# A change to a kernel

A Trainium2 kernel in Tile for eight cores. Each change is traced through the code before it is run; then its result is given, and at the end why.

## The inputs

From the reference program:

~~~python
kernel_name = 'mk_conv_seq_d2_conv_nchw256_258f44'
~~~

The reference program's inputs, by name, type and shape, before any split over the cores:

~~~text
x: bfloat16 [4, 256, 64, 64]
L0_conv_theta_w: bfloat16 [128, 256]
L0_conv_theta_b: bfloat16 [128]
L0_conv_phi_w: bfloat16 [128, 256]
L0_conv_phi_b: bfloat16 [128]
L0_conv_g_w: bfloat16 [128, 256]
L0_conv_g_b: bfloat16 [128]
L0_conv_w_w: bfloat16 [256, 128]
L0_conv_w_b: bfloat16 [256]
L0_conv_gamma: bfloat16 [256]
L0_conv_beta: bfloat16 [256]
L1_conv_theta_w: bfloat16 [32, 256]
L1_conv_theta_b: bfloat16 [32]
L1_conv_phi_w: bfloat16 [32, 256]
L1_conv_phi_b: bfloat16 [32]
L1_conv_g_w: bfloat16 [128, 256]
L1_conv_g_b: bfloat16 [128]
L1_conv_out_w: bfloat16 [256, 128]
L1_conv_out_b: bfloat16 [256]
L1_conv_gamma: bfloat16 [1]
~~~

## The kernel

This version passes the check below.

~~~python
from concourse import mybir
import concourse.bass as bass
from concourse.libnrt import logical_to_physical_core_id, PhysicalAddress, get_dma_mask_from_physical
AF = mybir.ActivationFunctionType
ALU = mybir.AluOpType
AX = mybir.AxisListType
BF = mybir.dt.bfloat16
F32 = mybir.dt.float32
NCH = 8
CW = 256
HALF = 2048.0
FULL = 4096.0
SHIFT = 45.0
def input_shard_spec():
    return {"x": (("core_a", "core_b"), None, "hbm", None)}
def _route(arm, dst_rank):
    r = arm.logical % 8
    base = arm.logical - r
    node = base + dst_rank
    dst = PhysicalAddress.from_phys(logical_to_physical_core_id(node % 128, node // 128, trn_type="TRN2"))
    mask = get_dma_mask_from_physical(arm.pa.phys, dst.phys)
    return dst, mask
def kernel(tc, ins, outs):
    nc = tc.nc
    with tc.sbuf_pool(name="sb", bufs=1) as pool, tc.psum_pool(name="ps", bufs=1) as pp:
        with tc.manual_schedule():
            _body(tc, nc, ins, outs, pool, pp)
def _body(tc, nc, ins, outs, pool, pp):
    out = outs[0]
    def T(shape, dt, name):
        return pool.tile(shape, dt, name=name)
    turn = {}
    def P(tag, shape, dt=F32):
        base, n, step = {"E": (0, 4, 1), "S": (0, 2, 2), "C": (4, 2, 1), "D": (6, 2, 1), "X": (0, 4, 1)}[tag]
        i = turn.get(tag, 0)
        turn[tag] = i + 1
        off = (base + (i % n) * step) * 2048
        return pp.tile(shape, dt, offset=off, bufs=1, name="ps_" + tag)
    def B(bank, shape, dt=F32):
        return pp.tile(shape, dt, offset=bank * 2048, bufs=1, name=f"ps_{bank}")
    V, A, G_, PE, SP = nc.vector, nc.scalar, nc.gpsimd, nc.tensor, nc.sync
    xx = T([128, 2, 2048], BF, "xx")
    xin = ins["x"][0].rearrange("(k p) a b -> p k (a b)", p=128)
    A.dma_start(out=xx[:, :, 256:512], in_=xin[:, :, 256:512])
    for lo, hi in ((0, 256), (512, 1024), (1024, 1536), (1536, 2048)):
        SP.dma_start(out=xx[:, :, lo:hi], in_=xin[:, :, lo:hi])
    wnat = T([128, 3, 256], BF, "wnat")
    for i, nm in enumerate(["phi", "g", "theta"]):
        SP.dma_start(out=wnat[:, i, :], in_=ins[f"L0_conv_{nm}_w"][:, :])
    wonat = T([128, 2, 128], BF, "wonat")
    SP.dma_start(out=wonat[:], in_=ins["L0_conv_w_w"].rearrange("(h p) i -> p h i", p=128))
    g1nat = T([128, 256], BF, "g1nat")
    SP.dma_start(out=g1nat[:], in_=ins["L1_conv_g_w"][:, :])
    ownat = T([128, 2, 128], BF, "ownat")
    SP.dma_start(out=ownat[:], in_=ins["L1_conv_out_w"].rearrange("(h p) i -> p h i", p=128))
    pid = SP.partition_id()
    A.preload_act_table_set("natural_log_exp_and_others")
    rowb = T([1, 2, 128], BF, "rowb")
    A.dma_start(out=rowb[:, 0, :], in_=ins["L0_conv_phi_b"].rearrange("(o c) -> o c", o=1))
    A.dma_start(out=rowb[:, 1, :], in_=ins["L0_conv_g_b"].rearrange("(o c) -> o c", o=1))
    ident = T([128, 128], BF, "ident")
    idf = T([128, 128], BF, "idf")
    V.memset(idf[:], 0.0)
    G_.affine_select(out=ident[:], in_=idf[:], compare_op=ALU.not_equal, fill=1.0, base=0,
                     pattern=[[-1, 128]], channel_multiplier=1)
    epsc = T([128, 1], F32, "epsc")
    V.memset(epsc[:], 1e-5)
    rowf = T([1, 2, 128], F32, "rowf")
    V.memset(rowf[:], 0.0)
    shf = T([128, 1], F32, "shf")
    V.memset(shf[:], -SHIFT)
    XT = T([128, 16, 257], BF, "XT")
    V.memset(XT[:, :, 256:257], 1.0)
    ones = T([128, 1], F32, "ones")
    V.memset(ones[:], 1.0)
    w1nat = T([96, 2, 256], BF, "w1nat")
    G_.memset(w1nat[:], 0.0)
    colb = T([128, 9], BF, "colb")
    tb1 = T([128, 1], BF, "tb1")
    G_.memset(tb1[:], 0.0)
    for i, nm in enumerate(["theta", "phi"]):
        for e in range(2):
            G_.dma_start(out=w1nat[64 * e:64 * e + 32, i, :], in_=ins[f"L1_conv_{nm}_w"][:, :])
    G_.dma_start(out=colb[:, 0:1], in_=ins["L0_conv_theta_b"].rearrange("(c o) -> c o", o=1))
    G_.dma_start(out=colb[:, 1:3], in_=ins["L0_conv_gamma"].rearrange("(h c) -> c h", h=2), allow_slow_non_contiguous=True)
    G_.dma_start(out=colb[:, 8:9], in_=ins["L1_conv_gamma"].rearrange("(o c) -> o c", o=1).broadcast_to([128, 1]))
    G_.dma_start(out=colb[:, 3:5], in_=ins["L0_conv_beta"].rearrange("(h c) -> c h", h=2), allow_slow_non_contiguous=True)
    G_.dma_start(out=colb[:, 5:6], in_=ins["L1_conv_g_b"].rearrange("(c o) -> c o", o=1))
    G_.dma_start(out=colb[:, 6:8], in_=ins["L1_conv_out_b"].rearrange("(h c) -> c h", h=2), allow_slow_non_contiguous=True)
    G_.dma_start(out=tb1[0:32, :], in_=ins["L1_conv_theta_b"].rearrange("(c o) -> c o", o=1))
    G_.dma_start(out=tb1[64:96, :], in_=ins["L1_conv_theta_b"].rearrange("(c o) -> c o", o=1))
    colf = T([128, 9], F32, "colf")
    tb1f = T([128, 1], F32, "tb1f")
    gT = T([128, 4, 132], BF, "gT")
    NM = T([128, 2, 97], BF, "NM")
    gamf = colf[:, 8:9]
    G_.tensor_scalar(rowf[:, 0, :], rowb[:, 0, :], HALF, None, ALU.mult)
    G_.memset(gT[:, :, 128:132], 1.0)
    G_.tensor_copy(colf[:], colb[:])
    G_.tensor_copy(tb1f[:], tb1[:])
    kt_rx = T([128, 128], BF, "kt_rx")
    st_rx = T([128, 8, 4], F32, "st_rx")
    phi_rx = T([96, 512], BF, "phi_rx")
    g_rx = T([128, 4, 132], BF, "g_rx")
    ok_rx = T([128, 8, 1], F32, "ok_rx")
    orx = [T([128, 8, 2, CW], BF, f"orx{k}") for k in range(NCH)]
    orx2 = [T([128, 8, 2, CW], BF, f"orx2_{k}") for k in range(NCH)]
    shared = [kt_rx, st_rx, phi_rx, g_rx, ok_rx] + orx + orx2
    with tc.collective(replica_groups=[list(range(8))], shared_outs=[s[:] for s in shared], sems=6 + 2 * NCH) as cc:
        def pair_send(dst_ap, src_ap, sem):
            for arm in tc.SwitchCoreId([mybir.EngineType.Pool], n=256):
                dst, mask = _route(arm, (arm.logical % 8) ^ 1)
                cc.remote_dma(dst_ap, src_ap, remote_sem=cc.sems[sem], pid=dst.pnc, routing_id=dst.rid,
                              dma_engine_mask=mask)
                cc.wait_inc(cc.sems[sem], bin(mask).count("1"), acquire=[dst_ap])
        def ctile(shape, dt=F32):
            return P("C", shape, dt)
        def dtile(shape, dt=F32):
            return P("D", shape, dt)
        def stile(shape, dt=F32):
            return P("S", shape, dt)
        def etile(shape, dt=F32):
            return P("E", shape, dt)
        wu = dtile([128, 128], BF)
        for _ in range(16):
            PE.transpose(wu[:], ident[:], ident[:])
        WT = T([128, 2, 384], BF, "WT")
        WoT = T([128, 256], BF, "WoT")
        outT = T([128, 256], BF, "outT")
        W1T = T([128, 2, 320], BF, "W1T")
        GG = []
        def xpose(q):
            ta = P("X", [128, 3, 256], BF)
            tb = P("X", [128, 1, 256], BF)
            for i in range(4):
                for k in range(2):
                    nt = q * 4 + i
                    dst = ta[:, i, k * 128:(k + 1) * 128] if i < 3 else tb[:, 0, k * 128:(k + 1) * 128]
                    PE.transpose(dst, xx[:, k, nt * 128:(nt + 1) * 128], ident[:])
            V.tensor_copy(XT[:, q * 4:q * 4 + 3, 0:256], ta[:])
            A.activation(out=XT[:, q * 4 + 3:q * 4 + 4, 0:256], in_=tb[:], func=AF.Copy)
        def gram(q):
            if q == 0:
                GG.append(ctile([128, 512]))
                GG.append(ctile([128, 512]))
            for i in range(4):
                nt = q * 4 + i
                PE.matmul(GG[0][:, 0:257], lhsT=XT[:, nt, 0:128], rhs=XT[:, nt, :], start=(nt == 0), stop=(nt == 15))
                PE.matmul(GG[1][:, 0:129], lhsT=XT[:, nt, 128:256], rhs=XT[:, nt, 128:257], start=(nt == 0), stop=(nt == 15))
        xpose(0)
        xpose(1)
        gram(0)
        xpose(2)
        gram(1)
        xpose(3)
        for k in range(2):
            wp = dtile([128, 3, 128], BF)
            for i in range(3):
                PE.transpose(wp[:, i, :], wnat[:, i, k * 128:(k + 1) * 128], ident[:])
            A.activation(out=WT[:, k, :], in_=wp[:].rearrange("p a b -> p (a b)"), func=AF.Copy)
        gram(2)
        wp = dtile([128, 2, 128], BF)
        for h in range(2):
            PE.transpose(wp[:, h, :], wonat[:, h, :], ident[:])
        A.activation(out=WoT[:], in_=wp[:].rearrange("p a b -> p (a b)"), func=AF.Copy)
        gram(3)
        G = T([128, 257], BF, "G")
        Gb = T([128, 257], BF, "Gb")
        G10 = T([128, 128], BF, "G10")
        A.activation(out=Gb[:, 128:257], in_=GG[1][:, 0:129], func=AF.Copy)
        V.tensor_copy(G[:], GG[0][:, 0:257])
        th0 = T([128, 2048], BF, "th0")
        thps = {}
        def theta0(q, ks=(0, 1)):
            if 0 in ks:
                thps[q] = etile([128, 512])
            tp = thps[q]
            for k in ks:
                PE.matmul(tp[:], lhsT=WT[:, k, 256:384], rhs=xx[:, k, q * 512:(q + 1) * 512], start=(k == 0), stop=(k == 1))
        def theta0_evac(q):
            A.activation(out=th0[:, q * 512:(q + 1) * 512], in_=thps[q][:], func=AF.Copy)
        scol = [G[:, 256:257], Gb[:, 256:257]]
        gblk = [[G[:, 0:128], G10[:]], [G[:, 128:256], Gb[:, 128:256]]]
        theta0(0)
        gtr = dtile([128, 128], BF)
        PE.transpose(gtr[:], G[:, 128:256], ident[:])
        A.activation(out=G10[:], in_=gtr[:], func=AF.Copy)
        theta0_evac(0)
        U = T([128, 2, 128], BF, "U")
        Uth = T([128, 2, 128], BF, "Uth")
        Up = dtile([128, 2, 128])
        def u_mm(dst, m, k, col):
            PE.matmul(dst[:, m, :], lhsT=gblk[m][k], rhs=WT[:, k, col:col + 128], start=(k == 0), stop=(k == 1))
        vps = ctile([1, 256])
        for k in range(2):
            PE.matmul(vps[:], lhsT=scol[k], rhs=WT[:, k, 0:256], start=(k == 0), stop=(k == 1))
        u_mm(Up, 1, 0, 0)
        u_mm(Up, 1, 1, 0)
        u_mm(Up, 0, 0, 0)
        u_mm(Up, 0, 1, 0)
        v2 = T([1, 256], BF, "v2")
        V.tensor_tensor(v2[:], vps[:], rowf[:].rearrange("p a b -> p (a b)"), ALU.add)
        A.activation(out=U[:], in_=Up[:], func=AF.Copy)
        theta0(1)
        theta0_evac(1)
        ktp = ctile([128, 128])
        for k in range(2):
            PE.matmul(ktp[:], lhsT=WT[:, k, 128:256], rhs=U[:, k, :], start=(k == 0), stop=False)
        PE.matmul(ktp[:], lhsT=rowb[:, 1, :], rhs=v2[:, 0:128], start=False, stop=False)
        PE.matmul(ktp[:], lhsT=v2[:, 128:256], rhs=rowb[:, 0, :], start=False, stop=True)
        KT = T([128, 128], BF, "KT")
        V.tensor_scalar(KT[:], ktp[:], 1.0 / FULL, None, ALU.mult)
        pair_send(kt_rx[:], KT[:], 0)
        vtp = ctile([1, 128])
        for k in range(2):
            PE.matmul(vtp[:], lhsT=scol[k], rhs=WT[:, k, 256:384], start=(k == 0), stop=(k == 1))
        Ut = dtile([128, 2, 128])
        for m in range(2):
            for k in range(2):
                u_mm(Ut, m, k, 256)
        A.activation(out=Uth[:], in_=Ut[:], func=AF.Copy)
        vtn = T([1, 128], BF, "vtn")
        vth = T([1, 128], BF, "vth")
        V.tensor_scalar(vtn[:], vtp[:], -1.0 / HALF, None, ALU.mult)
        V.tensor_copy(vth[:], vtp[:])
        mps = ctile([128, 1])
        for k in range(2):
            PE.matmul(mps[:], lhsT=WT[:, k, 256:384], rhs=scol[k], start=(k == 0), stop=(k == 1))
        muc = T([128, 1], BF, "muc")
        V.scalar_tensor_tensor(muc[:], mps[:], 1.0 / HALF, colf[:, 0:1], ALU.mult, ALU.add)
        Pps = dtile([128, 256])
        PE.matmul(Pps[:], lhsT=KT[:], rhs=WoT[:], start=True, stop=False)
        theta0(2)
        theta0_evac(2)
        theta0(3)
        theta0_evac(3)
        ttp = ctile([128, 128])
        for k in range(2):
            PE.matmul(ttp[:], lhsT=WT[:, k, 256:384], rhs=Uth[:, k, :], start=(k == 0), stop=False)
        PE.matmul(ttp[:], lhsT=vth[:], rhs=vtn[:], start=False, stop=True)
        Tc = T([128, 128], BF, "Tc")
        V.tensor_scalar(Tc[:], ttp[:], 1.0 / (8.0 * HALF), None, ALU.mult)
        def w1(k):
            wp = ctile([128, 320], BF)
            for i in range(2):
                PE.transpose(wp[:, i * 224:i * 224 + 96], w1nat[:, i, k * 128:(k + 1) * 128], ident[0:96, 0:96])
            PE.transpose(wp[:, 96:224], g1nat[:, k * 128:(k + 1) * 128], ident[:])
            V.tensor_copy(W1T[:, k, :], wp[:])
        w1(0)
        w1(1)
        phps = []
        gps = {}
        def phi_first(q):
            phps.append(etile([128, 512]))
            for k in range(2):
                PE.matmul(phps[q][0:96, :], lhsT=W1T[:, k, 224:320], rhs=xx[:, k, q * 512:(q + 1) * 512], start=(k == 0), stop=False)
        def g_first(q, bank):
            gps[q] = B(bank, [128, 512])
            for k in range(2):
                PE.matmul(gps[q][:], lhsT=W1T[:, k, 96:224], rhs=xx[:, k, q * 512:(q + 1) * 512], start=(k == 0), stop=False)
        phi_first(0)
        PE.matmul(Pps[:], lhsT=kt_rx[:], rhs=WoT[:], start=False, stop=True)
        Pb = T([128, 256], BF, "Pb")
        V.tensor_copy(Pb[:], Pps[:])
        PTps = dtile([128, 2, 128])
        for h in range(2):
            PE.matmul(PTps[:, h, :], lhsT=WoT[:, h * 128:(h + 1) * 128], rhs=KT[:], start=True, stop=False)
            PE.matmul(PTps[:, h, :], lhsT=WoT[:, h * 128:(h + 1) * 128], rhs=kt_rx[:], start=False, stop=True)
        PT = T([128, 2, 128], BF, "PT")
        A.activation(out=PT[:], in_=PTps[:], func=AF.Copy)
        phi_first(1)
        mub = ctile([128, 4])
        for h in range(2):
            PE.matmul(mub[:, h:h + 1], lhsT=Pb[:, h * 128:(h + 1) * 128], rhs=muc[:], start=True, stop=True)
            PE.matmul(mub[:, 2 + h:3 + h], lhsT=Pb[:, h * 128:(h + 1) * 128], rhs=colb[:, 0:1], start=True, stop=True)
        tpp = dtile([128, 2, 128])
        for h in range(2):
            PE.matmul(tpp[:, h, :], lhsT=Pb[:, h * 128:(h + 1) * 128], rhs=Tc[:], start=True, stop=True)
        phi_first(2)
        stat = T([128, 4], F32, "stat")
        mub_s = T([128, 2], F32, "mub_s")
        ptbs = T([128, 2], F32, "ptbs")
        A.activation(out=mub_s[:], in_=mub[:, 0:2], func=AF.Square, scale=0.3535533905932738)
        A.activation(out=stat[:, 2:4], in_=mub[:, 0:2], func=AF.Copy, scale=0.125)
        A.activation(out=ptbs[:], in_=mub[:, 2:4], func=AF.Copy)
        scr = T([128, 128], BF, "scr")
        qc = T([128, 2], F32, "qc")
        for h in range(2):
            V.scalar_tensor_tensor(scr[:], tpp[:, h, :], 1.0, PT[:, h, :], ALU.mult, ALU.mult, accum_out=qc[:, h:h + 1])
        V.tensor_tensor(stat[:, 0:2], qc[:], mub_s[:], ALU.add)
        inc = cc.remote_dma_broadcast_einops(st_rx[:], stat[:], remote_sem=cc.sems[1], repeat="R p f -> S p R f")
        cc.wait_inc(cc.sems[1], inc, acquire=[st_rx[:]])
        wp = B(7, [128, 2, 128], BF)
        for h in range(2):
            PE.transpose(wp[:, h, :], ownat[:, h, :], ident[:])
        phi_first(3)
        g_first(0, 4)
        g_first(1, 5)
        g_first(2, 6)
        bs = T([128, 4], F32, "bs")
        V.tensor_reduce(bs[:], st_rx[:].rearrange("p r f -> p f r"), axis=AX.X, op=ALU.add)
        nms = T([128, 2], F32, "nms")
        V.scalar_tensor_tensor(nms[:], bs[:, 2:4], -1.0, bs[:, 2:4], ALU.mult, ALU.mult)
        var = T([128, 2], F32, "var")
        for h in range(2):
            V.tensor_scalar(var[:, h:h + 1], bs[:, h:h + 1], nms[:, h:h + 1], 0.0, ALU.add, ALU.max)
        lnv = T([128, 2], F32, "lnv")
        rstd = T([128, 2], F32, "rstd")
        A.activation(out=lnv[:], in_=var[:], func=AF.Ln, bias=epsc[:])
        A.activation(out=rstd[:], in_=lnv[:], func=AF.Exp, scale=-0.5)
        A.activation(out=outT[:], in_=wp[:].rearrange("p a b -> p (a b)"), func=AF.Copy, scale=gamf)
        PTs = T([128, 2, 128], BF, "PTs")
        for h in range(2):
            V.tensor_scalar(PTs[:, h, :], PT[:, h, :], rstd[:, h:h + 1], colf[:, 1 + h:2 + h], ALU.mult, ALU.mult)
        dco = T([128, 2], F32, "dco")
        scl = T([128, 2], F32, "scl")
        dcb = T([128, 2], BF, "dcb")
        G_.tensor_tensor(scl[:], rstd[:], colf[:, 1:3], ALU.mult)
        G_.tensor_tensor(dco[:], ptbs[:], bs[:, 2:4], ALU.subtract)
        G_.tensor_tensor(dco[:], dco[:], scl[:], ALU.mult)
        G_.tensor_tensor(dco[:], dco[:], colf[:, 3:5], ALU.add)
        G_.tensor_copy(dcb[:], dco[:])
        Qp = B(7, [128, 320])
        Qa = T([128, 320], BF, "Qa")
        for h in range(2):
            PE.matmul(Qp[:, 224:320], lhsT=PTs[:, h, :], rhs=W1T[:, h, 224:320], start=(h == 0), stop=(h == 1))
        for h in range(2):
            PE.matmul(Qp[:, 0:224], lhsT=PTs[:, h, :], rhs=W1T[:, h, 0:224], start=(h == 0), stop=(h == 1))
        V.tensor_copy(Qa[:, 224:320], Qp[:, 224:320])
        V.tensor_copy(Qa[:, 0:224], Qp[:, 0:224])
        phi = T([96, 512], BF, "phi")
        pev = [T([128, 512], BF, f"pev{i}") for i in range(5)]
        pev4 = pev[4]
        pmx = [T([128, 256], BF, f"pmx{i}") for i in range(5)]
        def pool_psum(dst, src):
            V.tensor_reduce(dst.rearrange("p (y x) -> p y x", y=4),
                            src.rearrange("p (y dy x dx) -> p y x dy dx", y=4, dy=2, dx=2), axis=AX.XY, op=ALU.max)
        def phi_second(q):
            PE.matmul(phps[q][0:96, :], lhsT=Qa[:, 224:320], rhs=th0[:, q * 512:(q + 1) * 512], start=False, stop=True)
        csum = T([96, 1], F32, "csum")
        negc = T([96, 1], F32, "negc")
        pho = T([97, 512], BF, "pho")
        phr = T([97, 512], BF, "phr")
        def pool_a(i, np_):
            v = pev[i][0:np_].rearrange("p (y dy r) -> p y dy r", y=4, dy=2)
            V.tensor_tensor(pmx[i][0:np_].rearrange("p (y r) -> p y r", y=4), v[:, :, 0, :], v[:, :, 1, :], ALU.max)
        def pool_b(dst, i, np_):
            w = pmx[i][0:np_].rearrange("p (r dx) -> p r dx", dx=2)
            V.tensor_tensor(dst, w[:, :, 0], w[:, :, 1], ALU.max)
        def pool_p(i, src, np_):
            v = src.rearrange("p (y dy r) -> p y dy r", y=4, dy=2)
            G_.tensor_tensor(pmx[i][0:np_].rearrange("p (y r) -> p y r", y=4), v[:, :, 0, :], v[:, :, 1, :], ALU.max)
        def g_second(q):
            PE.matmul(gps[q][:], lhsT=Qa[:, 96:224], rhs=th0[:, q * 512:(q + 1) * 512], start=False, stop=True)
        for q in range(4):
            phi_second(q)
        A.activation(out=pev[0][0:96, :], in_=phps[1][0:96, :], func=AF.Copy)
        pool_psum(phi[:, 0:128], phps[0][0:96, :])
        A.activation(out=pev[1][0:96, :], in_=phps[2][0:96, :], func=AF.Copy)
        V.tensor_reduce(csum[:], phi[:, 0:128], axis=AX.X, op=ALU.add)
        pool_a(0, 96)
        V.tensor_scalar(negc[:], csum[:], -1.0 / 128.0, None, ALU.mult)
        pool_b(phi[:, 128:256], 0, 96)
        pool_a(1, 96)
        pool_b(phi[:, 256:384], 1, 96)
        pool_psum(phi[:, 384:512], phps[3][0:96, :])
        pair_send(phi_rx[:], phi[:], 2)
        V.tensor_scalar(pho[0:96, :], phi[:], negc[:], None, ALU.add)
        gpl = T([128, 512], BF, "gpl")
        tha = T([97, 2048], BF, "tha")
        def theta_mm(dst, lo, hi):
            for k in range(2):
                PE.matmul(dst, lhsT=W1T[:, k, 0:96], rhs=xx[:, k, lo:hi], start=(k == 0), stop=False)
            PE.matmul(dst, lhsT=Qa[:, 0:96], rhs=th0[:, lo:hi], start=False, stop=True)
        def theta(lo, hi, eng):
            tp = ctile([128, 512])
            src, dst = tp[0:96, 0:hi - lo], tha[0:96, lo:hi]
            theta_mm(src, lo, hi)
            if eng is V:
                V.tensor_scalar(dst, src, thb[:], None, ALU.add)
            else:
                A.activation(out=dst, in_=src, func=AF.Identity, bias=thb[:])
        g_second(0)
        cps = B(7, [128, 2 + CW])
        for k in range(2):
            PE.matmul(cps[0:96, 0:1], lhsT=W1T[:, k, 0:96], rhs=dcb[:, k:k + 1], start=(k == 0), stop=(k == 1))
        for k in range(2):
            PE.matmul(cps[:, 1:2], lhsT=W1T[:, k, 96:224], rhs=dcb[:, k:k + 1], start=(k == 0), stop=(k == 1))
        theta_mm(cps[0:96, 2:2 + CW], 0, CW)
        g_second(1)
        g_second(2)
        gps[3] = B(3, [128, 512])
        for k in range(2):
            PE.matmul(gps[3][:], lhsT=W1T[:, k, 96:224], rhs=xx[:, k, 1536:2048], start=(k == 0), stop=False)
        g_second(3)
        thb = T([96, 1], F32, "thb")
        gbc = T([128, 1], BF, "gbc")
        A.activation(out=pev[2][:], in_=gps[0][:], func=AF.Copy)
        A.activation(out=thb[:], in_=cps[0:96, 0:1], func=AF.Identity, bias=tb1f[0:96, :])
        A.activation(out=tha[0:96, 0:CW], in_=cps[0:96, 2:2 + CW], func=AF.Identity, bias=thb[:])
        A.activation(out=pev[3][:], in_=gps[2][:], func=AF.Copy)
        A.activation(out=pev4[:], in_=gps[3][:], func=AF.Copy)
        A.activation(out=gbc[:], in_=cps[:, 1:2], func=AF.Identity, bias=colf[:, 5:6])
        pool_a(2, 128)
        pool_b(gpl[:, 0:128], 2, 128)
        pool_psum(gpl[:, 128:256], gps[1][:])
        pool_a(3, 128)
        pool_b(gpl[:, 256:384], 3, 128)
        V.tensor_scalar(phr[0:96, :], phi_rx[:], negc[:], None, ALU.add)
        pool_a(4, 128)
        pool_b(gpl[:, 384:512], 4, 128)
        Psc = T([128, 256], BF, "Psc")
        fpss = T([128, 2], F32, "fpss")
        fin = T([128, 2], F32, "fin")
        def final_bias():
            for h in range(2):
                PE.matmul(fps[:, h:h + 1], lhsT=outT[:, h * 128:(h + 1) * 128], rhs=gbc[:], start=True, stop=True)
            V.tensor_copy(fpss[:], fps[:])
            G_.tensor_scalar(fin[:], colf[:, 6:8], gamf, None, ALU.mult)
            G_.tensor_tensor(fin[:], fin[:], fpss[:], ALU.add)
            G_.tensor_tensor(fin[:], fin[:], dco[:], ALU.add)
        mx = T([128, 4], F32, "mx")
        rl = T([128, NCH, 2], F32, "rl")
        PTl = [T([128, 2, 4, CW], BF, f"PTl{i}") for i in range(2)]
        att = [T([128, 2, 128], BF, f"att{i}") for i in range(2)]
        attT = [T([128, CW], BF, f"attT{i}") for i in range(2)]
        ot = [T([128, 2, CW], BF, f"ot{i}") for i in range(NCH)]
        keys = [pho, phr]
        vals = [gT, g_rx]
        def logits(c, hf, rows=32):
            s = stile([128, 2, 2, CW])
            for u in range(2):
                for e in range(2):
                    rg = 64 * e
                    jt = 2 * u + e
                    PE.matmul(s[:, e, u, :], lhsT=keys[hf][rg:rg + rows, jt * 128:(jt + 1) * 128],
                              rhs=tha[rg:rg + rows, c * CW:(c + 1) * CW], start=True, stop=True)
            return s
        def expo(c, hf, s, bias):
            kw = {"bias": bias} if bias is not None else {}
            A.activation(out=PTl[c % 2][:, hf], in_=s[:].rearrange("p e u i -> p (e u) i"), func=AF.Exp, **kw)
        apss = {}
        def pv(c):
            for t in range(2):
                ap_ = apss[c, t] = ctile([128, 132])
                n = 0
                for hf in range(2):
                    for sl in range(4):
                        jt = 2 * (sl % 2) + sl // 2
                        PE.matmul(ap_[:, 0:129], lhsT=PTl[c % 2][:, hf, sl, t * 128:(t + 1) * 128],
                                  rhs=vals[hf][:, jt, 0:129], start=(n == 0), stop=(n == 7))
                        n += 1
                V.reciprocal(rl[:, c, t:t + 1], ap_[:, 128:129])
                V.tensor_scalar(att[c % 2][:, t, :], ap_[:, 0:128], rl[:, c, t:t + 1], None, ALU.mult)
        ops = {}
        def out_first(c):
            ops[c] = dtile([128, 2, CW])
        def tpose(c):
            tp = dtile([128, 2, 128], BF)
            for t in range(2):
                PE.transpose(tp[:, t, :], att[c % 2][:, t, :], ident[:])
            V.tensor_copy(attT[c % 2][:], tp[:].rearrange("p t c -> p (t c)"))
        def out_mm(c, h, last):
            if not last:
                PE.matmul(ops[c][:, h, :], lhsT=Psc[:, h * 128:(h + 1) * 128], rhs=th0[:, c * CW:(c + 1) * CW], start=True, stop=False)
            else:
                PE.matmul(ops[c][:, h, :], lhsT=outT[:, h * 128:(h + 1) * 128], rhs=attT[c % 2][:], start=False, stop=True)
        def out_evac(c):
            for h in range(2):
                V.scalar_tensor_tensor(ot[c][:, h, :], ops[c][:, h, :], fin[:, h:h + 1], xx[:, h, c * CW:(c + 1) * CW], ALU.add, ALU.add)
        def send(c, slow=False):
            for arm in tc.SwitchCoreId([mybir.EngineType.Pool], n=256):
                r = arm.logical % 8
                if r == 0:
                    if not slow:
                        cc.wait_inc(cc.sems[4 + c], 3 * 16, acquire=[orx[c][:, 1:4]])
                        cc.wait_inc(cc.sems[4 + NCH + c], 4 * 8, acquire=[orx[c][:, 4:8]])
                    continue
                dst, mask = _route(arm, 0)
                sem = 5 + 2 * NCH if slow else 4 + c + (0 if r < 4 else NCH)
                cc.remote_dma((orx2 if slow else orx)[c][:, r, :, :], ot[c][:], remote_sem=cc.sems[sem], pid=dst.pnc,
                              routing_id=dst.rid, dma_engine_mask=mask)
        def stores(rx):
            ov = out.rearrange("b (h p) y x -> p b h (y x)", p=128)
            with tc.If(pid == 0):
                for c in range(NCH):
                    for r in range(8):
                        b, hf = r // 2, r % 2
                        src = ot[c][:] if r == 0 else rx[c][:, r, :, :]
                        SP.dma_start(out=ov[:, b, :, hf * 2048 + c * CW:hf * 2048 + (c + 1) * CW], in_=src)
        s0 = logits(0, 0)
        expo(0, 0, s0, shf[:])
        theta(CW, 512, V)
        gtp = dtile([128, 4, 128], BF)
        for q in range(4):
            PE.transpose(gtp[:, q, :], gpl[:, q * 128:(q + 1) * 128], ident[:])
        V.tensor_copy(gT[:, :, 0:128], gtp[:])
        pair_send(g_rx[:], gT[:], 3)
        s1 = logits(0, 1)
        expo(0, 1, s1, shf[:])
        pst = dtile([128, 256], BF)
        for h in range(2):
            PE.transpose(pst[:, h * 128:(h + 1) * 128], PTs[:, h, :], ident[:])
        V.tensor_copy(Psc[:], pst[:])
        theta(512, 1024, V)
        fps = dtile([128, 2])
        final_bias()
        theta(1024, 1536, V)
        theta(1536, 2048, V)
        s0 = logits(1, 0)
        s1 = logits(1, 1)
        for c in range(1, NCH + 1):
            pv(c - 1)
            if c < NCH:
                expo(c, 0, s0, shf[:])
            if c + 1 < NCH:
                s0 = logits(c + 1, 0)
            out_first(c - 1)
            for h in range(1):
                out_mm(c - 1, h, False)
            tpose(c - 1)
            if c < NCH:
                expo(c, 1, s1, shf[:])
            if c + 1 < NCH:
                s1 = logits(c + 1, 1)
            out_mm(c - 1, 0, True)
            out_mm(c - 1, 1, False)
            out_mm(c - 1, 1, True)
            out_evac(c - 1)
            send(c - 1)
        stores(orx)
        okt = T([128, 2 * NCH], F32, "okt")
        okc = T([128, 1], F32, "okc")
        rlv = rl[:].rearrange("p c t -> p (c t)")
        V.tensor_scalar(okt[:], rlv, 1e-30, None, ALU.is_gt)
        V.scalar_tensor_tensor(okt[:], rlv, 1e28, okt[:], ALU.is_lt, ALU.mult, accum_out=okc[:])
        inc = cc.remote_dma_broadcast_einops(ok_rx[:], okc[:], remote_sem=cc.sems[4 + 2 * NCH], repeat="R p f -> S p R f")
        cc.wait_inc(cc.sems[4 + 2 * NCH], inc, acquire=[ok_rx[:]])
        okp = ctile([1, 8])
        PE.matmul(okp[:], lhsT=ones[:], rhs=ok_rx[:].rearrange("p r f -> p (r f)"), start=True, stop=True)
        oks = T([1, 1], F32, "oks")
        V.tensor_reduce(oks[:], okp[:], axis=AX.X, op=ALU.add)
        bad = T([1, 1], mybir.dt.int32, "bad")
        V.tensor_scalar(bad[:], oks[:], 8.0 * 128 * 2 * NCH - 0.5, None, ALU.is_lt)
        redo = nc.values_load(bad[0:1, 0:1], min_val=0, max_val=1)
        with tc.If(redo):
            G_.memset(NM[:], 0.0)
            for t in (pho, phr):
                G_.memset(t[32:33, :], 1.0)
                G_.memset(t[96:97, :], 1.0)
            for c in range(NCH):
                for t in range(2):
                    s = stile([128, 2, 512])
                    for hf in range(2):
                        PE.matmul(s[:, hf, :], lhsT=tha[0:32, c * CW + t * 128:c * CW + (t + 1) * 128], rhs=keys[hf][0:32, :], start=True, stop=True)
                    V.tensor_reduce(mx[:, t:t + 1], s[:].rearrange("p f j -> p (f j)"), axis=AX.X, op=ALU.max)
                for e in range(2):
                    V.tensor_scalar(NM[:, :, 32 + 64 * e:33 + 64 * e], mx[:, 0:2].unsqueeze(2), -1.0, None, ALU.mult)
                np_ = dtile([128, 2, 128], BF)
                for t in range(2):
                    PE.transpose(np_[0:97, t, :], NM[:, t, :], ident[:])
                npv = np_[:].rearrange("p t c -> p (t c)")
                for rr in (32, 96):
                    V.tensor_copy(tha[rr:rr + 1, c * CW:(c + 1) * CW], npv[rr:rr + 1, :])
                for hf in range(2):
                    expo(c, hf, logits(c, hf, 33), None)
                pv(c)
                tpose(c)
                out_first(c)
                for h in range(2):
                    out_mm(c, h, False)
                    out_mm(c, h, True)
                out_evac(c)
                send(c, slow=True)
            for arm in tc.SwitchCoreId([mybir.EngineType.Pool], n=256):
                if arm.logical % 8 == 0:
                    cc.wait_inc(cc.sems[5 + 2 * NCH], NCH * (3 * 16 + 4 * 8), acquire=[o[:, 1:8] for o in orx2])
            stores(orx2)
~~~

## The check

Each version is built for the chip and then run in the instruction-level simulator with its race detector on. The run must end, and the outputs must be finite and agree with the reference within bounds. A version can fail by a data race, a semaphore race, a deadlock, NaN or inf, wrong values, a read of memory that it has not written, or a refusal by the build. The simulator fills memory that was never written with NaN and refuses most reads of bytes that still belong to an earlier tile. Tile gives a tile its slot at its first write; tiles of one tag take their slots in the order in which the code first writes them, while other ready work may be reordered; a deadlock over slots is found when the kernel is built. The race detector takes semaphore waits and drains, with what follows from them, as order. Queue order serves between TensorE's matmuls and transposes, except in the row-tile case below; on another engine it does not order a compute instruction's write after an earlier compute instruction's read, whatever the distance. It also counts as data races, when nothing orders them, two engines on one PSUM bank and 32-partition quadrant, reads included; two matmuls from different row tiles of one tiling mode into one bank and quadrant; and two Pool instructions in which different Q7 cores both read or both write the same 16 partitions, the cores being counted from each operand's start partition. A wait on an engine's compute instruction covers its earlier compute instructions. Most reads of SBUF or PSUM bytes last written under another tensor's name are refused, padding included.

## Change 1, to the kernel above

~~~diff
--- before.py
+++ after.py
@@ -179,13 +179,31 @@
                 PE.matmul(tp[:], lhsT=WT[:, k, 256:384], rhs=xx[:, k, q * 512:(q + 1) * 512], start=(k == 0), stop=(k == 1))
         def theta0_evac(q):
             A.activation(out=th0[:, q * 512:(q + 1) * 512], in_=thps[q][:], func=AF.Copy)
+        def w1(k):
+            wp = P("X", [128, 320], BF)
+            for i in range(2):
+                PE.transpose(wp[:, i * 224:i * 224 + 96], w1nat[:, i, k * 128:(k + 1) * 128], ident[0:96, 0:96])
+            PE.transpose(wp[:, 96:224], g1nat[:, k * 128:(k + 1) * 128], ident[:])
+            V.tensor_copy(W1T[:, k, :], wp[:])
+        phps = []
+        gps = {}
+        def phi_first(q):
+            phps.append(etile([128, 512]))
+            for k in range(2):
+                PE.matmul(phps[q][0:96, :], lhsT=W1T[:, k, 224:320], rhs=xx[:, k, q * 512:(q + 1) * 512], start=(k == 0), stop=False)
+        def g_first(q, bank):
+            gps[q] = B(bank, [128, 512])
+            for k in range(2):
+                PE.matmul(gps[q][:], lhsT=W1T[:, k, 96:224], rhs=xx[:, k, q * 512:(q + 1) * 512], start=(k == 0), stop=False)
+        def g_second(q):
+            PE.matmul(gps[q][:], lhsT=Qtg[:, 96:224], rhs=th0[:, q * 512:(q + 1) * 512], start=False, stop=True)
         scol = [G[:, 256:257], Gb[:, 256:257]]
         gblk = [[G[:, 0:128], G10[:]], [G[:, 128:256], Gb[:, 128:256]]]
-        theta0(0)
+        w1(0)
+        w1(1)
         gtr = dtile([128, 128], BF)
         PE.transpose(gtr[:], G[:, 128:256], ident[:])
         A.activation(out=G10[:], in_=gtr[:], func=AF.Copy)
-        theta0_evac(0)
         U = T([128, 2, 128], BF, "U")
         Uth = T([128, 2, 128], BF, "Uth")
         Up = dtile([128, 2, 128])
@@ -201,8 +219,8 @@
         v2 = T([1, 256], BF, "v2")
         V.tensor_tensor(v2[:], vps[:], rowf[:].rearrange("p a b -> p (a b)"), ALU.add)
         A.activation(out=U[:], in_=Up[:], func=AF.Copy)
-        theta0(1)
-        theta0_evac(1)
+        theta0(0)
+        theta0_evac(0)
         ktp = ctile([128, 128])
         for k in range(2):
             PE.matmul(ktp[:], lhsT=WT[:, k, 128:256], rhs=U[:, k, :], start=(k == 0), stop=False)
@@ -230,35 +248,15 @@
         V.scalar_tensor_tensor(muc[:], mps[:], 1.0 / HALF, colf[:, 0:1], ALU.mult, ALU.add)
         Pps = dtile([128, 256])
         PE.matmul(Pps[:], lhsT=KT[:], rhs=WoT[:], start=True, stop=False)
-        theta0(2)
-        theta0_evac(2)
-        theta0(3)
-        theta0_evac(3)
+        theta0(1)
+        theta0_evac(1)
         ttp = ctile([128, 128])
         for k in range(2):
             PE.matmul(ttp[:], lhsT=WT[:, k, 256:384], rhs=Uth[:, k, :], start=(k == 0), stop=False)
         PE.matmul(ttp[:], lhsT=vth[:], rhs=vtn[:], start=False, stop=True)
+        theta0(2, (0,))
         Tc = T([128, 128], BF, "Tc")
         V.tensor_scalar(Tc[:], ttp[:], 1.0 / (8.0 * HALF), None, ALU.mult)
-        def w1(k):
-            wp = ctile([128, 320], BF)
-            for i in range(2):
-                PE.transpose(wp[:, i * 224:i * 224 + 96], w1nat[:, i, k * 128:(k + 1) * 128], ident[0:96, 0:96])
-            PE.transpose(wp[:, 96:224], g1nat[:, k * 128:(k + 1) * 128], ident[:])
-            V.tensor_copy(W1T[:, k, :], wp[:])
-        w1(0)
-        w1(1)
-        phps = []
-        gps = {}
-        def phi_first(q):
-            phps.append(etile([128, 512]))
-            for k in range(2):
-                PE.matmul(phps[q][0:96, :], lhsT=W1T[:, k, 224:320], rhs=xx[:, k, q * 512:(q + 1) * 512], start=(k == 0), stop=False)
-        def g_first(q, bank):
-            gps[q] = B(bank, [128, 512])
-            for k in range(2):
-                PE.matmul(gps[q][:], lhsT=W1T[:, k, 96:224], rhs=xx[:, k, q * 512:(q + 1) * 512], start=(k == 0), stop=False)
-        phi_first(0)
         PE.matmul(Pps[:], lhsT=kt_rx[:], rhs=WoT[:], start=False, stop=True)
         Pb = T([128, 256], BF, "Pb")
         V.tensor_copy(Pb[:], Pps[:])
@@ -268,7 +266,7 @@
             PE.matmul(PTps[:, h, :], lhsT=WoT[:, h * 128:(h + 1) * 128], rhs=kt_rx[:], start=False, stop=True)
         PT = T([128, 2, 128], BF, "PT")
         A.activation(out=PT[:], in_=PTps[:], func=AF.Copy)
-        phi_first(1)
+        theta0(2, (1,))
         mub = ctile([128, 4])
         for h in range(2):
             PE.matmul(mub[:, h:h + 1], lhsT=Pb[:, h * 128:(h + 1) * 128], rhs=muc[:], start=True, stop=True)
@@ -276,7 +274,7 @@
         tpp = dtile([128, 2, 128])
         for h in range(2):
             PE.matmul(tpp[:, h, :], lhsT=Pb[:, h * 128:(h + 1) * 128], rhs=Tc[:], start=True, stop=True)
-        phi_first(2)
+        theta0(3)
         stat = T([128, 4], F32, "stat")
         mub_s = T([128, 2], F32, "mub_s")
         ptbs = T([128, 2], F32, "ptbs")
@@ -290,13 +288,16 @@
         V.tensor_tensor(stat[:, 0:2], qc[:], mub_s[:], ALU.add)
         inc = cc.remote_dma_broadcast_einops(st_rx[:], stat[:], remote_sem=cc.sems[1], repeat="R p f -> S p R f")
         cc.wait_inc(cc.sems[1], inc, acquire=[st_rx[:]])
-        wp = B(7, [128, 2, 128], BF)
+        theta0_evac(2)
+        theta0_evac(3)
+        wp = dtile([128, 2, 128], BF)
         for h in range(2):
             PE.transpose(wp[:, h, :], ownat[:, h, :], ident[:])
-        phi_first(3)
+        A.activation(out=outT[:], in_=wp[:].rearrange("p a b -> p (a b)"), func=AF.Copy, scale=gamf)
+        for q in range(4):
+            phi_first(q)
         g_first(0, 4)
         g_first(1, 5)
-        g_first(2, 6)
         bs = T([128, 4], F32, "bs")
         V.tensor_reduce(bs[:], st_rx[:].rearrange("p r f -> p f r"), axis=AX.X, op=ALU.add)
         nms = T([128, 2], F32, "nms")
@@ -308,7 +309,6 @@
         rstd = T([128, 2], F32, "rstd")
         A.activation(out=lnv[:], in_=var[:], func=AF.Ln, bias=epsc[:])
         A.activation(out=rstd[:], in_=lnv[:], func=AF.Exp, scale=-0.5)
-        A.activation(out=outT[:], in_=wp[:].rearrange("p a b -> p (a b)"), func=AF.Copy, scale=gamf)
         PTs = T([128, 2, 128], BF, "PTs")
         for h in range(2):
             V.tensor_scalar(PTs[:, h, :], PT[:, h, :], rstd[:, h:h + 1], colf[:, 1 + h:2 + h], ALU.mult, ALU.mult)
@@ -320,58 +320,42 @@
         G_.tensor_tensor(dco[:], dco[:], scl[:], ALU.mult)
         G_.tensor_tensor(dco[:], dco[:], colf[:, 3:5], ALU.add)
         G_.tensor_copy(dcb[:], dco[:])
-        Qp = B(7, [128, 320])
-        Qa = T([128, 320], BF, "Qa")
-        for h in range(2):
-            PE.matmul(Qp[:, 224:320], lhsT=PTs[:, h, :], rhs=W1T[:, h, 224:320], start=(h == 0), stop=(h == 1))
-        for h in range(2):
-            PE.matmul(Qp[:, 0:224], lhsT=PTs[:, h, :], rhs=W1T[:, h, 0:224], start=(h == 0), stop=(h == 1))
-        V.tensor_copy(Qa[:, 224:320], Qp[:, 224:320])
-        V.tensor_copy(Qa[:, 0:224], Qp[:, 0:224])
+        Qp1 = B(7, [128, 96])
+        Qp2 = B(6, [128, 224])
+        Qphi = T([128, 96], BF, "Qphi")
+        Qtg = T([128, 224], BF, "Qtg")
+        for h in range(2):
+            PE.matmul(Qp1[:], lhsT=PTs[:, h, :], rhs=W1T[:, h, 224:320], start=(h == 0), stop=(h == 1))
+        for h in range(2):
+            PE.matmul(Qp2[:], lhsT=PTs[:, h, :], rhs=W1T[:, h, 0:224], start=(h == 0), stop=(h == 1))
+        V.tensor_copy(Qphi[:], Qp1[:])
+        A.activation(out=Qtg[:], in_=Qp2[:], func=AF.Copy)
         phi = T([96, 512], BF, "phi")
-        pev = [T([128, 512], BF, f"pev{i}") for i in range(5)]
-        pev4 = pev[4]
-        pmx = [T([128, 256], BF, f"pmx{i}") for i in range(5)]
+        pev = [T([128, 512], BF, f"pev{i}") for i in range(6)]
+        pmx = [T([128, 256], BF, f"pmx{i}") for i in range(6)]
         def pool_psum(dst, src):
             V.tensor_reduce(dst.rearrange("p (y x) -> p y x", y=4),
                             src.rearrange("p (y dy x dx) -> p y x dy dx", y=4, dy=2, dx=2), axis=AX.XY, op=ALU.max)
         def phi_second(q):
-            PE.matmul(phps[q][0:96, :], lhsT=Qa[:, 224:320], rhs=th0[:, q * 512:(q + 1) * 512], start=False, stop=True)
+            PE.matmul(phps[q][0:96, :], lhsT=Qphi[:], rhs=th0[:, q * 512:(q + 1) * 512], start=False, stop=True)
         csum = T([96, 1], F32, "csum")
         negc = T([96, 1], F32, "negc")
         pho = T([97, 512], BF, "pho")
         phr = T([97, 512], BF, "phr")
         def pool_a(i, np_):
-            v = pev[i][0:np_].rearrange("p (y dy r) -> p y dy r", y=4, dy=2)
-            V.tensor_tensor(pmx[i][0:np_].rearrange("p (y r) -> p y r", y=4), v[:, :, 0, :], v[:, :, 1, :], ALU.max)
+            V.tensor_tensor(pmx[i][0:np_], pev[i][0:np_, 0:256], pev[i][0:np_, 256:512], ALU.max)
         def pool_b(dst, i, np_):
-            w = pmx[i][0:np_].rearrange("p (r dx) -> p r dx", dx=2)
-            V.tensor_tensor(dst, w[:, :, 0], w[:, :, 1], ALU.max)
-        def pool_p(i, src, np_):
-            v = src.rearrange("p (y dy r) -> p y dy r", y=4, dy=2)
-            G_.tensor_tensor(pmx[i][0:np_].rearrange("p (y r) -> p y r", y=4), v[:, :, 0, :], v[:, :, 1, :], ALU.max)
-        def g_second(q):
-            PE.matmul(gps[q][:], lhsT=Qa[:, 96:224], rhs=th0[:, q * 512:(q + 1) * 512], start=False, stop=True)
-        for q in range(4):
-            phi_second(q)
-        A.activation(out=pev[0][0:96, :], in_=phps[1][0:96, :], func=AF.Copy)
-        pool_psum(phi[:, 0:128], phps[0][0:96, :])
-        A.activation(out=pev[1][0:96, :], in_=phps[2][0:96, :], func=AF.Copy)
-        V.tensor_reduce(csum[:], phi[:, 0:128], axis=AX.X, op=ALU.add)
-        pool_a(0, 96)
-        V.tensor_scalar(negc[:], csum[:], -1.0 / 128.0, None, ALU.mult)
-        pool_b(phi[:, 128:256], 0, 96)
-        pool_a(1, 96)
-        pool_b(phi[:, 256:384], 1, 96)
-        pool_psum(phi[:, 384:512], phps[3][0:96, :])
-        pair_send(phi_rx[:], phi[:], 2)
-        V.tensor_scalar(pho[0:96, :], phi[:], negc[:], None, ALU.add)
+            w = pmx[i][0:np_].rearrange("p (y dy r) -> p y dy r", y=4, dy=2)
+            V.tensor_tensor(dst.rearrange("p (y r) -> p y r", y=4), w[:, :, 0, :], w[:, :, 1, :], ALU.max)
+        def evac_dx(i, src, np_):
+            A.activation(out=pev[i][0:np_].rearrange("p (dx r) -> p dx r", dx=2),
+                         in_=src.rearrange("p (r dx) -> p dx r", dx=2), func=AF.Copy)
         gpl = T([128, 512], BF, "gpl")
         tha = T([97, 2048], BF, "tha")
         def theta_mm(dst, lo, hi):
             for k in range(2):
                 PE.matmul(dst, lhsT=W1T[:, k, 0:96], rhs=xx[:, k, lo:hi], start=(k == 0), stop=False)
-            PE.matmul(dst, lhsT=Qa[:, 0:96], rhs=th0[:, lo:hi], start=False, stop=True)
+            PE.matmul(dst, lhsT=Qtg[:, 0:96], rhs=th0[:, lo:hi], start=False, stop=True)
         def theta(lo, hi, eng):
             tp = ctile([128, 512])
             src, dst = tp[0:96, 0:hi - lo], tha[0:96, lo:hi]
@@ -380,35 +364,47 @@
                 V.tensor_scalar(dst, src, thb[:], None, ALU.add)
             else:
                 A.activation(out=dst, in_=src, func=AF.Identity, bias=thb[:])
-        g_second(0)
+        thb = T([96, 1], F32, "thb")
+        gbc = T([128, 1], BF, "gbc")
+        for q in range(4):
+            phi_second(q)
         cps = B(7, [128, 2 + CW])
         for k in range(2):
             PE.matmul(cps[0:96, 0:1], lhsT=W1T[:, k, 0:96], rhs=dcb[:, k:k + 1], start=(k == 0), stop=(k == 1))
         for k in range(2):
             PE.matmul(cps[:, 1:2], lhsT=W1T[:, k, 96:224], rhs=dcb[:, k:k + 1], start=(k == 0), stop=(k == 1))
         theta_mm(cps[0:96, 2:2 + CW], 0, CW)
+        g_second(0)
         g_second(1)
-        g_second(2)
-        gps[3] = B(3, [128, 512])
-        for k in range(2):
-            PE.matmul(gps[3][:], lhsT=W1T[:, k, 96:224], rhs=xx[:, k, 1536:2048], start=(k == 0), stop=False)
-        g_second(3)
-        thb = T([96, 1], F32, "thb")
-        gbc = T([128, 1], BF, "gbc")
-        A.activation(out=pev[2][:], in_=gps[0][:], func=AF.Copy)
+        for q, bank in ((2, 6), (3, 3)):
+            g_first(q, bank)
+            g_second(q)
+        for q in (1, 2, 3):
+            evac_dx(q - 1, phps[q][0:96, :], 96)
         A.activation(out=thb[:], in_=cps[0:96, 0:1], func=AF.Identity, bias=tb1f[0:96, :])
         A.activation(out=tha[0:96, 0:CW], in_=cps[0:96, 2:2 + CW], func=AF.Identity, bias=thb[:])
-        A.activation(out=pev[3][:], in_=gps[2][:], func=AF.Copy)
-        A.activation(out=pev4[:], in_=gps[3][:], func=AF.Copy)
-        A.activation(out=gbc[:], in_=cps[:, 1:2], func=AF.Identity, bias=colf[:, 5:6])
-        pool_a(2, 128)
-        pool_b(gpl[:, 0:128], 2, 128)
-        pool_psum(gpl[:, 128:256], gps[1][:])
+        evac_dx(3, gps[0][:], 128)
+        evac_dx(4, gps[1][:], 128)
+        evac_dx(5, gps[2][:], 128)
+        pool_psum(phi[:, 0:128], phps[0][0:96, :])
+        pool_a(0, 96)
+        V.tensor_reduce(csum[:], phi[:, 0:32], axis=AX.X, op=ALU.add)
+        pool_b(phi[:, 128:256], 0, 96)
+        V.tensor_scalar(negc[:], csum[:], -1.0 / 32.0, None, ALU.mult)
+        pool_a(1, 96)
+        pool_b(phi[:, 256:384], 1, 96)
+        pool_a(2, 96)
+        pool_b(phi[:, 384:512], 2, 96)
+        pair_send(phi_rx[:], phi[:], 2)
+        V.tensor_scalar(pho[0:96, :], phi[:], negc[:], None, ALU.add)
         pool_a(3, 128)
-        pool_b(gpl[:, 256:384], 3, 128)
+        pool_a(4, 128)
+        pool_b(gpl[:, 0:128], 3, 128)
+        pool_b(gpl[:, 128:256], 4, 128)
+        pool_a(5, 128)
+        pool_psum(gpl[:, 384:512], gps[3][:])
+        pool_b(gpl[:, 256:384], 5, 128)
         V.tensor_scalar(phr[0:96, :], phi_rx[:], negc[:], None, ALU.add)
-        pool_a(4, 128)
-        pool_b(gpl[:, 384:512], 4, 128)
         Psc = T([128, 256], BF, "Psc")
         fpss = T([128, 2], F32, "fpss")
         fin = T([128, 2], F32, "fin")
@@ -492,25 +488,26 @@
         expo(0, 0, s0, shf[:])
         theta(CW, 512, V)
         gtp = dtile([128, 4, 128], BF)
-        for q in range(4):
+        for q in (0, 1, 2, 3):
             PE.transpose(gtp[:, q, :], gpl[:, q * 128:(q + 1) * 128], ident[:])
         V.tensor_copy(gT[:, :, 0:128], gtp[:])
         pair_send(g_rx[:], gT[:], 3)
         s1 = logits(0, 1)
         expo(0, 1, s1, shf[:])
+        A.activation(out=gbc[:], in_=cps[:, 1:2], func=AF.Identity, bias=colf[:, 5:6])
         pst = dtile([128, 256], BF)
         for h in range(2):
             PE.transpose(pst[:, h * 128:(h + 1) * 128], PTs[:, h, :], ident[:])
-        V.tensor_copy(Psc[:], pst[:])
+        A.activation(out=Psc[:], in_=pst[:], func=AF.Copy)
         theta(512, 1024, V)
         fps = dtile([128, 2])
         final_bias()
-        theta(1024, 1536, V)
-        theta(1536, 2048, V)
         s0 = logits(1, 0)
         s1 = logits(1, 1)
         for c in range(1, NCH + 1):
             pv(c - 1)
+            if c in (1, 2):
+                theta(512 + 512 * c, 1024 + 512 * c, V)
             if c < NCH:
                 expo(c, 0, s0, shf[:])
             if c + 1 < NCH:
~~~

### Trace

1. The hunks, in order.
- `w1`, `phi_first`, `g_first` and `g_second` are defined earlier. `w1` takes tag "X" instead of "C" and runs before `gtr`. `theta0(0)` leaves that place.
- `theta0(0)` and its evacuation go after `U`; `theta0(1)` after the first `Pps` matmul; `theta0(2)` is split into k=0 and k=1.
- The old `w1`/`phi_first(0..2)` sites are removed; `theta0(3)` is put after `tpp`.
- Evacuations 2 and 3 follow the stat broadcast. The `ownat` tile becomes `dtile` instead of `B(7)`, its `outT` copy moves up, all four `phi_first` follow, and `g_first(2, 6)` leaves.
- `Qp`/`Qa` split into `Qp1` (bank 7)/`Qphi` and `Qp2` (bank 6)/`Qtg`. Pooling is rewritten as `evac_dx`, `pool_a`, `pool_b`. `csum` covers 32 columns.
- The order of g, phi, cps matmuls and evacuations changes; `g_first(3, 3)` now precedes the reads of `phps[1..3]`.
- `gbc` moves behind `expo(0, 1, s1, shf[:])`; `Psc` goes to ScalarE; two `theta` calls move into the loop.

2. X and E. `xpose` takes eight X tiles, turns 0 to 7, so `w1(0)` and `w1(1)` are turns 8 and 9, banks 0 and 1. Their former occupants are q=2's `ta`, `tb`, already copied to `XT`. Each `wp` is copied by `V.tensor_copy(W1T[:, k, :], wp[:])` before `theta0(0)` (E turn 0, bank 0) and `theta0(1)` (bank 1). Widths 0:96, 96:224, 224:320 fill the 320 columns. This part is in order.

3. `theta0(2, (0,))` opens bank 2 and `theta0(2, (1,))` ends the group. Does another `start` in bank 2 fall between them? `Pps` is in bank 7, `PTps` in bank 6; none touches bank 2. Evacuations 2 and 3 stand before `phi_first(0..3)`, E turns 4 to 7, banks 0 to 3. So `phps[3]` is bank 3.

4. C turns: GG 0, 1; `vps` 2; `ktp` 3; `vtp` 4; `mps` 5; `ttp` 6; `mub` 7 (bank 5). Two fewer than before, so parity is unchanged. `mub` is read by three ACTIVATEs before `g_first(1, 5)`; `ttp` is read before `g_first(0, 4)`. Closed by those reads.

5. D turns, counted in full: `wu` 0, WT's `wp` 1 and 2, WoT's `wp` 3, `gtr` 4, `Up` 5, `Ut` 6, `Pps` 7, `PTps` 8, `tpp` 9, and now the `ownat` `wp` 10 (bank 6). The next, `gtp`, is turn 11: 6 + 11 % 2 = bank 7. Before the change `gtp` was turn 10, bank 6. So the changed `wp = dtile(...)` shifts every later D tile by one bank.

6. `Qp2 = B(6, ...)` follows the `outT` read of bank 6, and `Qtg` reads it before `g_first(2, 6)`. `Qp1` in bank 7 is read by `V.tensor_copy(Qphi[:], Qp1[:])` before `cps = B(7, ...)`. `tpp` (bank 7) is read by the `qc` loop earlier. These are in order.

7. Bank 3. `for q, bank in ((2, 6), (3, 3)): g_first(q, bank)` writes `gps[3]` in bank 3. In code order, only afterwards does `evac_dx(2, phps[3][0:96, :], 96)` read `phps[3]`, also in bank 3. Is there a cycle on the engines? TensorE at `g_first(3, 3)` would wait for ScalarE's evacuation; that evacuation needs `phi_second(3)`, which TensorE issued earlier. ScalarE's earlier work is `Qtg` and `evac_dx(0)`, `evac_dx(1)`, which need no later TensorE work. Queue-wise it can progress if the release is known ahead; a strictly code-ordered slot assignment would already stick here. Which of these the manual schedule does is not printed.

8. Bank 7. `cps` holds the `gbc` source in column 1. Its last reader is now `A.activation(out=gbc[:], in_=cps[:, 1:2], ...)`, placed after `expo(0, 1, s1, shf[:])`. But `gtp` takes bank 7 at `PE.transpose(gtp[:, q, :], ...)`, before `s1 = logits(0, 1)`. Could it proceed?
- TensorE: `gtp` transposes need bank 7 released, so they need `gbc`.
- ScalarE: `gbc` stands behind `expo(0, 1)`, which needs `s1`.
- TensorE: `logits(0, 1)` stands behind the `gtp` transposes.
The body is under `tc.manual_schedule()`, so queue order is code order: a closed cycle. The earlier code broke it twice, with `gtp` in bank 6 and `gbc` before the logits. No line in the new text breaks it.

9. Could the old tile simply be overwritten instead? Then `gbc` would read bytes last written as `gtp`, and would be refused. But a tile gets its slot at its first write only once the earlier holder is done, so the wait comes first.

10. Pooling. `evac_dx` writes two 256-column halves by dx; `pool_a` takes their max, giving (y 4, dy 2, r 32); `pool_b` halves it to 128. The shapes agree. `negc` over 32 columns shifts `pho` and `phr` alike on one core, so each query's logits move by a common amount and softmax is unchanged.

11. `theta` in the loop: c=1 writes columns 1024:1536, c=2 writes 1536:2048. `logits(4)` is issued at c=3 and `logits(6)` at c=5, both after those writes. C banks alternate 4 and 5, with each tile read by its own evacuation. `Psc` written by ScalarE from PSUM `pst` (D turn 12, bank 6) is legal; `gps[2]` in that bank was read by `evac_dx(5)`.

12. Weighing. The bank 7 cycle in step 8 is certain on code order, and the bank 3 inversion in step 7 may meet the same fate earlier. A stale-tile refusal is the lesser possibility, if explicit offsets carried no wait. The forecast is a deadlock over PSUM slots, found at the build.

Verdict before the run: it deadlocks (chance of passing: 4 in 100).

### Result

The version deadlocked.

~~~text
concourse.bass_interp.DeadlockException: Deadlock detected!
Tile ps_D_1597 (needed by I-1598, InstMatmult from kernel.py::492) is waiting for a slot of tag 'offset=14336 bytes=2048 bufs=1 align_bytes=32' of pool 'ps' (bufs=1); all of that tag's slots are held by ps_7_1010.
If the tiles on a line above must be live at the same time, raise bufs= for their tag or give some of them another tag.
If tiles on the same bytes must be live at the same time, give one of them other bytes, for example with offset= or a larger ring window.
Core 0, ins I-1599, InstMatmult from kernel.py::492 deadlocked waiting for instruction I-1598, InstMatmult from kernel.py::492 to start in instruction I-1599
Core 0, ins I-1600, InstMatmult from kernel.py::492 deadlocked waiting for instruction I-1599, InstMatmult from kernel.py::492 to start in instruction I-1600
Core 0, ins I-1602, InstTensorCopy from kernel.py::493 deadlocked waiting for instruction I-1599, InstMatmult from kernel.py::492 to complete in instruction I-1602
Core 0, ins I-1602, InstTensorCopy from kernel.py::493 deadlocked waiting for instruction I-1601, InstMatmult from kernel.py::492 to complete in instruction I-1602
Core 0, ins I-1602, InstTensorCopy from kernel.py::493 deadlocked waiting for instruction I-1600, InstMatmult 
~~~

## Trying a fix

Step 8 found it: offset 14336 = 7 × 2048 is bank 7; `ps_D_1597` is `gtp`, first written by I-1598, and `ps_7_1010` is `cps`, kept by `gbc`. That read must precede the transposes; placed after `expo(0, 0, ...)` it still follows the first exponentials.

~~~diff
--- before.py
+++ after.py
@@ -488,4 +488,5 @@
         expo(0, 0, s0, shf[:])
         theta(CW, 512, V)
+        A.activation(out=gbc[:], in_=cps[:, 1:2], func=AF.Identity, bias=colf[:, 5:6])
         gtp = dtile([128, 4, 128], BF)
         for q in (0, 1, 2, 3):
@@ -495,5 +496,4 @@
         s1 = logits(0, 1)
         expo(0, 1, s1, shf[:])
-        A.activation(out=gbc[:], in_=cps[:, 1:2], func=AF.Identity, bias=colf[:, 5:6])
         pst = dtile([128, 256], BF)
         for h in range(2):
~~~

ScalarE needs only `logits(0, 0)` before `gbc`, and TensorE issues those matmuls before `gtp`, so bank 7 is released. The later D tiles, `pst` in bank 6 and `fps` in bank 7, find their former readers already queued. Bank 3 waits across engines without a cycle, since TensorE reached I-1598. No tile or byte is added. The remaining risk is a hidden race or a value fault in the new pooling. Chance of passing: 88 in 100.

The patched version passed the check.

The run confirms that reading `cps` before `gtp` takes bank 7 breaks the cycle; the patched version was not run on a chip. The patch cures the fault for the check and keeps the rest of the change. It gives up having `gbc` behind `expo(0, 1, ...)`. Right after the `tha[0:96, 0:CW]` ACTIVATE would be another place. The forecast's "ScalarE needs only `logits(0, 0)`" is too narrow: `gbc` also needs the `cps` matmuls and the ScalarE work ahead of it. Its "must precede the transposes" holds for the order of execution; in the code, what the cycle turns on is that `gbc` stands ahead of `expo(0, 1, ...)` on ScalarE's queue.

## Why change 1 failed

For tiles placed by offset that overlap, Tile keeps the first writes in program order, and each waits for the last use of the tiles written earlier on its bytes. That is settled from the tools' source, and the message shows such a wait. That the queues keep code order is a reading of `tc.manual_schedule()`, which the repair bears out. Before the change the bank 6 place of `gtp` and the early `gbc` each sufficed.

On a chip. The build stops while the instructions are being ordered, so no program exists and nothing reaches a chip.

The trace in hindsight. The forecast was right. Step 8 decided it, resting on step 5's count of D turns; both hold.

Step 7 left open whether the bank 3 order, `g_first(3, 3)` before the read of `phps[3]`, would stick, and step 12 ranked it as possibly earlier. It does not block, and the patched version keeps that order unchanged. The reader needs `phi_second(3)`, issued earlier on TensorE, and the ScalarE work ahead of it needs no later TensorE work. A wait for a reader that stands later in the code is no cycle by itself when that reader is on another queue and free to run.

Step 9 is settled too: explicit offsets do carry a wait, so the first write of `gtp` is held back and the stale-tile refusal that step 12 kept as a lesser possibility does not arise.

To carry over. When a change adds a tile to a rotating PSUM tag or delays a reader of a PSUM tile, recount the bank of every later tile of that tag, then check that no last reader of a bank's earlier tile stands, on its own queue, behind work that needs, directly or through other engines, the new occupant's first write or something its engine issues after it.
